# A change to a kernel

A Trainium2 kernel in raw Bass. Each change is traced through the code before it is run; then its result is given, and at the end why.

## The inputs

The reference program's inputs, by name, type and shape:

~~~text
L0_attn_x: float32 [4, 1024, 256]
L0_attn_norm1_w: float32 [256]
L0_attn_Wx: float32 [256, 256]
L0_attn_Wy: float32 [256, 256]
L0_attn_conv_w: float32 [4, 256]
L0_attn_conv_b: float32 [256]
L0_attn_Wi: float32 [256, 256]
L0_attn_Wa: float32 [256, 256]
L0_attn_lam: float32 [256]
L0_attn_Wo: float32 [256, 256]
L0_attn_norm2_w: float32 [256]
L0_attn_Wg: float32 [256, 1024]
L0_attn_Wu: float32 [256, 1024]
L0_attn_Wd: float32 [1024, 256]
L0_ffn_W1: float32 [256, 1024]
L0_ffn_b1: float32 [1024]
L0_ffn_W2: float32 [1024, 256]
L0_ffn_b2: float32 [256]
~~~

## The kernel

This version passes the check below. Parts that the changes do not touch are left out, as marked.

~~~python
from contextlib import ExitStack
import concourse.bass as bass
from concourse import mybir
FP32 = mybir.dt.float32
FP32R = mybir.dt.float32r
ACT = mybir.ActivationFunctionType
ALU = mybir.AluOpType
P = 128
T = 512
TT = T // P
TAPS = 4
LOOKBACK = TAPS - 1
# ... lines 13 to 21 left out
def griffin_mlp_kernel(nc, x, norm1_w, Wx, Wy, conv_w, conv_b, Wi, Wa, lam, Wo, norm2_w, Wg, Wu, Wd,
                       W1, b1, W2, b2, out):
    B, S, D = x.shape
# ... lines 25 to 34 left out
    with ctx:
# ... lines 36 to 163 left out
        BLOCKWISE = 3
# ... lines 165 to 259 left out
        uT_hi_ready = sem("uT_hi_ready")
        uT_lo_ready = sem("uT_lo_ready")
# ... lines 262 to 268 left out
        s1_ready = sem("s1_ready")
# ... lines 270 to 299 left out
        def _(sync):
# ... lines 301 to 318 left out
            def move_t(c):
                sync.wait_ge(t_blocks_ready, KD * (c - BLOCKWISE + 1))
# ... lines 321 to 326 left out
            def move_u(c):
                sync.wait_ge(u_blocks_ready, KD * (c - BLOCKWISE + 1))
# ... lines 329 to 347 left out
            for c in range(2, CHUNKS):
# ... lines 349 to 358 left out
                if c >= BLOCKWISE:
# ... lines 360 to 378 left out
        def _(pe):
# ... lines 380 to 434 left out
                for h in range(2):
                    for m in range(KD):
                        if m == 0 and h == 1:
                            pe.wait_ge(vecs_ready, 1)
                        cols = first_span(h)
                        for k in range(KD):
                            if m == 0:
                                pe.wait_ge(first_tT_ready[h], k + 1)
                            last = nc.tensor.matmul(psum[2 * m + h][:, 0:cols.stop - cols.start],
                                                    raw_weight("x")[:, k, m * P:(m + 1) * P],
                                                    first_tT[0][:, k, cols], start=(k == 0), stop=(k == KD - 1))
                        last.then_inc(half_wx_done if h == 0 else wx_done, 1)
            def second_x(m, k):
                pe.wait_ge(second_tT_ready[k], 1)
                if k == 0:
                    pe.wait_ge(tanh_i_ready, KD)
                last = raw_step(psum[MIX + m][:, :], "x", m, k, first_tT[1])
                if k == KD - 1:
                    last.then_inc(wx_done, 1)
            def half_step(bank, n, k, h, moving):
                for m in range(KD):
                    last = nc.tensor.matmul(pair_bank(bank, h)[:, m, :], raw_weight(n)[:, k, m * P:(m + 1) * P],
                                            moving[:, k, half(h)], start=(k == 0 and m == 0), stop=(k == KD - 1),
                                            skip_group_check=True)
                return last
            def first_gates(h):
                pe.wait_ge(w_loaded["a"], DMA)
                pe.wait_ge(w_loaded["i"], DMA)
                steps = [("a", 0), ("i", 0), ("a", 1), ("i", 1)] if h == 0 else [("a", 0), ("a", 1), ("i", 0), ("i", 1)]
                for n, k in steps:
                    pe.wait_ge(half_taps_added if h == 0 else taps_added, taps_done(0, LOOKBACK - 1, k))
                    last = half_step(SECOND if n == "a" else MIX, n, k, h, xb)
                    if k == KD - 1:
                        last.then_inc(wa_done if n == "a" else wi_done, 1)
            def first_y(h):
                for k in range(KD):
                    last = half_step(DOWN, "y", k, h, first_tT[0])
                last.then_inc(wy_done, 1)
            def first_out(q):
                pe.wait_ge(tanh_a_ready, q + 1)
                pe.wait_ge(hy_ready, q + 1)
                for k in range(KD):
                    for tt in (2 * q, 2 * q + 1):
                        last = nc.tensor.matmul(half_bank(SECOND, tt), gy[:, k, toks(tt)], raw_weight("o")[:, k, :],
                                                start=k == 0 and tt % 2 == 0, stop=k == KD - 1,
                                                skip_group_check=True)
                last.then_inc(wo_done, 1)
            def mix_x(c, ms=range(KD)):
                pe.wait_ge(tT_lo_ready, 2 * (c - 2) + 2)
                for m in ms:
                    if c != BLOCKWISE:
                        pe.wait_ge(h1_ready, 2 * (c - 1) + m + 1)
                    product(psum[MIX + m][:, :], "x", m, tT_hi, tT_lo).then_inc(wx_done, 1)
            def mix_decay(c, bank=MIX):
                pe.wait_ge(xb_lo_ready, 2 * (c - 1) + 2)
                for m in range(KD):
                    product(psum[bank + m][:, :], "a", m, mT_hi, mT_lo).then_inc(wa_done, 1)
            def mix_input(c, bank=MIX):
                for m in range(KD):
                    if bank == MIX:
                        pe.wait_ge(tanh_a_ready, 2 * c + m + 1)
                    product(psum[bank + m][:, :], "i", m, mT_hi, mT_lo).then_inc(wi_done, 1)
            def mix_y(c, bank=MIX):
                for m in range(KD):
                    if bank == MIX:
                        pe.wait_ge(tanh_i_ready, 2 * c + m + 1)
                    product(psum[bank + m][:, :], "y", m, tT_hi, tT_lo).then_inc(wy_done, 1)
            def mix_out(c, bank=MIX, qs=range(PAIRS)):
                pe.wait_ge(hy_lo_ready, 2 * (c - 1) + 2)
                for tt in range(2 * qs[0], 2 * qs[-1] + 2):
                    for k in range(KD):
                        last = product_by_tokens(half_bank(bank, tt), "o", k, mT_hi[:, k, toks(tt)],
                                                 mT_lo[:, k, toks(tt)], k == 0 and tt % 2 == 0, k == KD - 1)
                    if tt % 2:
                        last.then_inc(wo_done, 1)
            def transpose_u(c):
                pe.wait_ge(u_ready, u_tiles(c))
                transposed(normed, uT_done)
            def first_transpose_x1():
                pe.wait_ge(x1_ready, TT)
# ... lines 515 to 532 stand in the diff
                    pe.wait_ge(gu_ready, r)
                elif r >= 2:
                    pe.wait_ge(gelu_ready, r if r in (KH - 1, KH) or r > FROM else r - 1)
                    if r > FROM:
# ... lines 537 to 543 stand in the diff
                last.then_inc(gate_done, 1)
            def up(r):
                m = r % KH
                if r == 0:
                    split_done("u")
                if r > PACED:
                    pe.wait_ge(gelu_ready, r)
                    pe.wait_ge(hid_hi_ready, r - LAG_UP)
                elif r >= 2:
                    pe.wait_ge(gu_ready, r if r in (KH - 1, KH) or r > FROM else r - 1)
                    if r > FROM:
                        pe.wait_ge(hid_hi_ready, 2 * (r - FROM))
                product(up_bank(r)[:, :], "u", m, uT_hi, uT_lo).then_inc(up_done, 1)
            def down(r):
                c, m = divmod(r, KH)
                pe.wait_ge(gu_lo_ready, r + 1)
                if r == 0:
                    pe.wait_ge(gy_ready, 2 * KD)
                elif m == 0:
                    pe.wait_ge(s1_ready, 2 * c)
                for tt in range(TT):
                    last = product_by_tokens(half_bank(DOWN, tt), "d", m, gu_hi[:, r % SLOTS, toks(tt)],
                                             gu_lo[:, r % SLOTS, toks(tt)], m == 0 and tt % 2 == 0, m == KH - 1)
                last.then_inc(d_done, 1)
            def step_up(i):
                q, m = divmod(i, KH)
                if m == 0:
                    pe.wait_ge(x1T_lo_ready, 2 * LAST + q + 1)
                if i < 2:
                    pe.wait_ge(hid_hi_ready, UNITS - KH - 1 + i)
                elif i == 3:
                    pe.wait_ge(x1T_lo_ready, 2 * LAST + 2)
                elif i >= 4:
                    pe.wait_ge(step_hi_ready, i - 3)
                cols = slice(m * P, (m + 1) * P)
                for k in range(KD):
                    nc.tensor.matmul(step_bank(i), w_hi["1"][:, k, cols], x1T_hi[:, k, half(q)], start=(k == 0),
                                     stop=False)
                    nc.tensor.matmul(step_bank(i), w_hi["1"][:, k, cols], x1T_lo[:, k, half(q)], start=False,
                                     stop=False)
                    last = nc.tensor.matmul(step_bank(i), w_lo["1"][:, k, cols], x1T_hi[:, k, half(q)], start=False,
                                            stop=(k == KD - 1))
                last.then_inc(step_w1_done, 1)
            def step_tile(i, tt):
                m = i % KH
                at = step_cols(i).start + tt % 2 * P
                first = m == 0 and tt in (0, TT - 1)
                return product_by_tokens(last_sum(tt), "2", m, hid_hi[:, i % SLOTS, at:at + P],
                                         hid_lo[:, i % SLOTS, at:at + P], first, m == KH - 1)
            def step_down(i):
                pe.wait_ge(step_lo_ready, i + 1)
                if i == 0:
                    pe.wait_ge(s1_ready, 2 * CHUNKS)
                if i == KH:
                    pe.wait_ge(s2_ready, 2 * LAST)
                for tt in (0, 1) if i < KH else (2, 3):
                    last = step_tile(i, tt)
                last.then_inc(step_e_done, 1)
            def last_second():
                for w in range(UNITS - LAG_UP, UNITS - KH):
                    mlp_up(w)
                    mlp_down(w - 1)
                for q in range(PAIRS):
                    pe.wait_ge(x1_ready, TT * LAST + 2 * q + 2)
                    for tt in (2 * q, 2 * q + 1):
                        for f in range(KD):
                            last = nc.tensor.transpose(pair_bank(MIX, q)[:, f, (tt % 2) * P:(tt % 2 + 1) * P],
                                                       rows[LAST % 2][:, tt, f * P:(f + 1) * P], ident[:, :])
                    last.then_inc(x1T_done, 1)
                mlp_down(UNITS - KH - 1)
                for i in range(STEPS - 2):
                    step_up(i)
                    if i == 2:
                        pe.wait_ge(b2_added, TT * LAST + 1)
                        pe.wait_ge(s1_ready, 2 * CHUNKS)
                        nc.tensor.matmul(last_sum(2), ident[:, :], rows[LAST % 2][:, 2, :], start=True, stop=False,
                                         skip_group_check=True)
                    if i >= 2:
                        step_down(i - 2)
                step_up(STEPS - 2)
# ... lines 624 to 767 left out
        def _(act):
# ... lines 769 to 828 left out
            def split_t_hi(c):
                act.wait_ge(t_blocks_moved, OFF_MOVES * (c - BLOCKWISE + 1))
                act.wait_ge(t_diagonal_placed, GROUPS * (c - BLOCKWISE + 1))
# ... lines 832 to 834 left out
            def move_u(c):
                act.wait_ge(u_blocks_ready, KD * (c - BLOCKWISE + 1))
                for i, j in OFF_DIAGONAL[:ACT_MOVES]:
                    move_block(act, flat(u_blocks), flat(u_raw), u_blocks_moved, i, j)
            def split_last_u_hi():
                for f in range(KD):
                    act.wait_ge(uT_done, 2 * BLOCKWISE + f + 1)
                    nc.scalar.activation(uT_hi[:, f, :], psum[MIX + f][:, :], ACT.Copy).then_inc(uT_hi_ready, 1)
            def split_u_hi(c):
                act.wait_ge(up_done, KH * c)
                act.wait_ge(u_blocks_moved, OFF_MOVES * (c - BLOCKWISE + 1))
                act.wait_ge(u_diagonal_placed, GROUPS * (c - BLOCKWISE + 1))
                for f in range(KD):
                    nc.scalar.activation(uT_hi[:, f, :], u_raw[:, f, :], ACT.Copy).then_inc(uT_hi_ready, 1)
# ... lines 849 to 865 left out
            def conv_start(c, m):
# ... lines 867 to 869 left out
                if c >= BLOCKWISE:
# ... lines 871 to 910 left out
            def gelu_y(c, bank=MIX):
# ... lines 912 to 917 left out
                for m in range(KD):
                    act.wait_ge(wy_done, 2 * c + m + 1)
                    dst, projected = gy[:, m, :], psum[bank + m][:, :]
                    if c >= BLOCKWISE:
# ... lines 922 to 947 left out
            def gelu_gate(r):
# ... lines 949 to 952 left out
                if KH * BLOCKWISE <= r < KH * LAST:
# ... lines 954 to 1000 left out
            def first_period(r):
# ... lines 1002 to 1033 left out
                if r == 7:
# ... lines 1035 to 1038 left out
                    split_hi_by_pairs(uT_hi, n, SECOND, uT_done, uT_hi_ready)
            def round_of(r):
# ... lines 1041 to 1082 left out
                for w in second_units(r):
                    relu(w)
                    if w == 2:
                        split_hi(uT_hi, uT_done, uT_hi_ready, n)
# ... lines 1087 to 1150 left out
            split_hi_by_pairs(uT_hi, 0, GATE, uT_done, uT_hi_ready)
# ... lines 1152 to 1172 left out
        def _(dve):
# ... lines 1174 to 1191 left out
            def split_u_lo(c):
                for f in range(KD):
                    dve.wait_ge(uT_hi_ready, 2 * c + f + 1)
                    transposes = u_raw[:, f, :] if c < LAST else psum[MIX + f][:, :]
                    nc.vector.tensor_tensor(uT_lo[:, f, :], transposes, uT_hi[:, f, :].bitcast(FP32),
                                            ALU.subtract).then_inc(uT_lo_ready, 1)
            def transpose_x1_blocks(c):
                if c + 1 < BLOCKWISE:
                    dve.wait_ge(uT_done, 2 * (c + 2))
                elif c + 1 == LAST:
                    dve.wait_ge(uT_done, 2 * BLOCKWISE + 2)
                else:
                    dve.wait_ge(u_blocks_ready, KD * (c + 2 - BLOCKWISE))
# ... lines 1205 to 1332 left out
            def statistics(c, i, q, sum_ready):
                row = rows[c % 2]
                dve.wait_ge(sum_ready, 2 * c + q + 1)
                if c >= 1:
                    dve.wait_ge(ve_done[i], 2 * c)
                for tt in (2 * q, 2 * q + 1):
                    nc.vector.bn_stats(ln_stats[i][:, tt, :], row[:, tt, :]).then_inc(bn_done[i], 1)
                for tt in (2 * q, 2 * q + 1):
                    dve.wait_ge(bn_done[i], 4 * c + tt + 1)
                    last = nc.vector.bn_aggr(ln_mv[i][:, tt, :], ln_stats[i][:, tt, :])
                last.then_inc(mv_done[i], 1)
# ... lines 1344 to 1355 left out
            def first_sum(c):
# ... lines 1357 to 1363 left out
                for q in range(PAIRS):
                    nc.vector.tensor_tensor(pair_of(rows[c % 2], q), psum[DOWN + q][:, :], pair_of(h1[c % 2], q),
                                            ALU.add).then_inc(s1_ready, 1)
# ... lines 1367 to 1373 left out
            def gate_times_up(r):
# ... lines 1375 to 1377 left out
                if KH * BLOCKWISE <= r < KH * LAST:
# ... lines 1379 to 1428 left out
            def first_period(r):
# ... lines 1430 to 1471 left out
                if r == 7:
                    add_mix(n, 1)
                    split_lo(tT_lo, tT_hi, tT_hi_ready, tT_lo_ready, 0, bank=SECOND)
                    first_sum(0)
                    split_lo_by_pairs(uT_lo, uT_hi, 1, SECOND, uT_hi_ready, uT_lo_ready)
            def round_of(r):
                p, m = divmod(r, KH)
                n, f, s = p + 1, p - 1, p - 2
                mixing, first, second = n < CHUNKS, 0 <= f < CHUNKS, 0 <= s < CHUNKS
                if r == KH + 4 or m == 1 and f >= 1 and first:
                    normalise(f, 0, 0, x1_ready)
                    normalise(f, 0, 1, x1_ready)
                if r == KH + 4:
                    weight_lo("2", ks=[1])
                if r == FROM:
                    split_lo(x1T_lo, x1T_hi, x1T_hi_ready, x1T_lo_ready, f)
                if first and by_blocks(f):
                    if m == 1:
                        transpose_x1_blocks(f)
                    if m == 3 and not mixing:
                        split_x1_lo(f)
                if m == 4 and second:
                    second_sum(s)
                if m == 5 and mixing and p == 1:
                    scan_both(n)
                if m == (7 if p == 1 else 6) and mixing:
                    for q in range(PAIRS):
                        add_mix(n, q)
                if m == 6 and second:
                    statistics(s, 1, 0, s2_ready)
                    statistics(s, 1, 1, s2_ready)
                if m == 5 and mixing and p >= 2:
                    hy_lo(n)
                if units(r):
                    gate_times_up(r)
                if m == 5 and p >= 2 and n < LAST:
                    transpose_blocks(n + 1)
                if m == 6 and p >= 2 and n < LAST:
                    transpose_u_blocks(n)
                if m == 7 and p >= 2 and n < LAST:
                    split_t_lo(n + 1)
                if m == 7 and n == LAST:
                    split_u_lo(n)
                if mixing:
                    if r == 2 * KH:
                        split_t_lo(n)
                    if r == KH:
                        convolve_half(n, 0, 0)
                    if r == KH + 1:
                        convolve_half(n, 1, 0)
                    if m == 1 and p >= 2:
                        convolve(n, 0)
                    if m == 2:
                        xb_lo(n)
                    if m == 4:
                        gated_input(n)
                    if m == 5 and p == 1:
                        gated(n)
                    if r == FROM:
                        hy_lo(n)
                if units(r):
                    gate_lo(r)
                if m == 3 and mixing and first and by_blocks(f):
                    split_x1_lo(f)
                if m == 7 and mixing and p >= 2 and n < LAST:
                    split_u_lo(n)
                if m == 7 and second:
                    normalise(s, 1, 0, out_ready)
                    normalise(s, 1, 1, out_ready)
                if mixing:
                    if r == KH:
                        convolve_half(n, 0, 1)
                    if r == KH + 1:
                        convolve_half(n, 1, 1)
                        convolve(n, 2)
                    if m == 1 and p >= 2:
                        convolve(n, 1)
                        convolve(n, 2)
                    if m == 4:
                        room(n)
                        if p >= 2:
                            scan_both(n)
# ... lines 1554 to 1561 stand in the diff
                for w in second_units(r):
                    hidden_lo(w)
# ... lines 1564 to 1569 stand in the diff
                if r == KH + 3:
                    statistics(0, 0, 0, s1_ready)
                    statistics(0, 0, 1, s1_ready)
                    weight_lo("1", ks=[1])
                    weight_lo("2", ks=[0])
            steps = 0
            def lam_stepped(ins):
                nonlocal steps
                steps += 1
                ins.then_inc(lam_step, 1)
                dve.wait_ge(lam_step, steps)
            for q in range(PAIRS):
                first_norm_t(q)
            dve.wait_ge(vecs_ready, 1)
            dve.wait_ge(tT_done, 1)
            for f in range(KD):
                nc.vector.tensor_scalar(first_tT[0][:, f, half(0)], pair_bank(MIX, 0)[:, f, :], vec("n1", f), None,
                                        ALU.mult).then_inc(first_tT_ready[0], 1)
            dve.wait_ge(lam_exp, 1)
            lam_stepped(nc.vector.tensor_scalar(z, e, 2.0, None, ALU.add))
            lam_stepped(nc.vector.reciprocal(s, z))
            lam_stepped(nc.vector.tensor_tensor(s, s, e, ALU.mult))
            lam_stepped(nc.vector.tensor_tensor(z, s, s, ALU.mult))
            lam_stepped(nc.vector.tensor_scalar(poly, z, series[4], None, ALU.mult))
            lam_stepped(nc.vector.scalar_tensor_tensor(poly, poly, series[3], z, ALU.add, ALU.mult))
            for c in (2, 1):
                lam_stepped(nc.vector.scalar_tensor_tensor(poly, poly, series[c], z, ALU.add, ALU.mult))
            for h in range(2):
                for m in range(KD):
                    first_convolve(m, h)
            first_square(0)
            first_gated_input(0)
            first_square(1)
            dve.wait_ge(tT_done, 4)
            nc.vector.tensor_scalar(first_tT[1][:, 0, :], psum[GATE][:, :], vec("n1", 0), None,
                                    ALU.mult).then_inc(second_tT_ready[0], 1)
            first_gated_input(1)
            first_scan_input(0)
            for m in range(KD):
                first_scan(0, m)
            first_scan_input(1)
            first_gated(0)
            for m in range(KD):
                first_scan(1, m)
            first_gated(1)
            add_mix(0, 0, bank=SECOND)
            weight_lo("g", "n2", ks=[0])
            add_mix(0, 1, bank=SECOND)
            weight_lo("g", "n2", ks=[1])
            dve.wait_ge(h_ready, 2)
            for m in range(KD):
                nc.vector.tensor_copy(h_last[:, m:m + 1], xv[:, m, T - 1:T]).then_inc(h_saved, 1)
            dve.wait_ge(tT_done, 4)
            for tt in (0, 1, 3):
                dve.wait_ge(rms2_rstd, tt // 2 + 1)
                nc.vector.tensor_scalar(normed[:, tt, :], h1[0][:, tt, :], rstd2[:, tt:tt + 1], None,
                                        ALU.mult).then_inc(first_u_ready, 1)
            split_lo_by_pairs(uT_lo, uT_hi, 0, GATE, uT_hi_ready, uT_lo_ready)
            weight_lo("u", "n2")
            weight_lo("d", ks=[0])
            convolve_half(1, 0, 0)
            for r in range(KH):
                first_period(r)
            for r in range(KH, UNITS):
                round_of(r)
            dve.wait_ge(d_done, UNITS)
            dve.wait_ge(xh_ready, 2 * LAST)
            dve.wait_ge(out_stored[LAST % 2], LAST // 2 * PAIRS * DMA)
            for q in range(PAIRS):
                nc.vector.tensor_tensor(pair_of(rows[LAST % 2], q), psum[DOWN + q][:, :], pair_of(h1[LAST % 2], q),
                                        ALU.add).then_inc(s1_ready, 1)
                if q == 1:
                    hidden_lo(UNITS - LAG_UP)
                statistics(LAST, 0, q, s1_ready)
            normalise(LAST, 0, 0, x1_ready)
            hidden_lo(UNITS - LAG_UP + 1)
            normalise(LAST, 0, 1, x1_ready)
            hidden_lo(UNITS - LAG_UP + 2)
            for q in range(PAIRS):
                dve.wait_ge(x1T_hi_ready, 2 * LAST + q + 1)
                nc.vector.tensor_tensor(x1T_lo[:, :, half(q)], pair_bank(MIX, q),
                                        x1T_hi[:, :, half(q)].bitcast(FP32), ALU.subtract).then_inc(x1T_lo_ready, 1)
            for i in range(STEPS):
# ... lines 1653 to 1655 left out
                if i in (3, 4):
                    statistics(LAST - 1, 1, i - 3, s2_ready)
                if i in (5, 6):
                    normalise(LAST - 1, 1, i - 5, out_ready)
                if i == 10:
                    dve.wait_ge(step_e_done, KH)
                    dve.wait_ge(b2_added, TT * CHUNKS)
                    total = pair_of(rows[LAST % 2], 0)
                    nc.vector.tensor_tensor(total, psum[DOWN][:, :], total, ALU.add).then_inc(s2_ready, 1)
                if i == 11:
                    statistics(LAST, 1, 0, s2_ready)
                if i == 13:
                    normalise(LAST, 1, 0, out_ready)
            for tt in (2, 3):
                last_tile_statistics(tt)
            for tt in (2, 3):
                last_tile_norm(tt)
        @block.gpsimd
        def _(pool):
            def first_rms(c, ss, squared, ms_done, rstd, rstd_ready):
                for q in range(PAIRS):
                    tiles = slice(2 * q, 2 * q + 2)
                    pool.wait_ge(squared, 2 * c + q + 1)
                    nc.gpsimd.tensor_scalar(rstd[:, tiles], ss[:, tiles], 1.0 / D, RMS_EPS, ALU.mult,
                                            ALU.add).then_inc(ms_done, 1)
                    pool.wait_ge(ms_done, 2 * c + q + 1)
                    nc.gpsimd.tensor_tensor(rstd[:, tiles], rstd[:, tiles], minus_half[:, tiles],
                                            ALU.pow).then_inc(rstd_ready, 1)
            def rms(count, ss, squared, ms_done, rstd, rstd_ready):
                pool.wait_ge(squared, count)
                nc.gpsimd.tensor_scalar(rstd[:, :], ss[:, :], 1.0 / D, RMS_EPS, ALU.mult,
                                        ALU.add).then_inc(ms_done, 1)
                pool.wait_ge(ms_done, count)
                nc.gpsimd.tensor_tensor(rstd[:, :], rstd[:, :], minus_half[:, :], ALU.pow).then_inc(rstd_ready, 1)
            def norm_t(c):
                if c == 1:
                    pool.wait_ge(tT_done, 2)
                else:
                    pool.wait_ge(wy_done, 2 * c)
                pool.wait_ge(rms1_rstd, x_squares(c))
                for tt in range(TT):
                    dst = flat(t_raw)[:, tt * D:(tt + 1) * D] if c >= BLOCKWISE else normed[:, tt, :]
                    nc.gpsimd.tensor_scalar(dst, xs[c % 2][:, tt, :], rstd1[:, tt:tt + 1], 0.0,
                                            ALU.mult, ALU.add).then_inc(t_ready, 1)
            def head(c):
                if c >= 1:
                    pool.wait_ge(hy_ready, 2 * c)
                if c % 2 == 0:
                    nc.gpsimd.memset(xv[:, :, 0:LOOKBACK], 0.0).then_inc(xhead_ready, 1)
                else:
                    if c == 1:
                        pool.wait_ge(xraw_ready, 2)
                    else:
                        pool.wait_ge(xtail_saved, c - 1)
                    nc.gpsimd.tensor_copy(xv[:, :, 0:LOOKBACK], xtail[:, :, :]).then_inc(xhead_ready, 1)
            def tail(c):
                pool.wait_ge(xhead_ready, c + 1)
                pool.wait_ge(xraw_ready, 2 * c + 2)
                nc.gpsimd.tensor_copy(xtail[:, :, :], xv[:, :, T:T + LOOKBACK]).then_inc(xtail_saved, 1)
            def norm_u(c):
                rms(h1_squares(c), ss2, h1_squared, rms2_ms, rstd2, rms2_rstd)
                if c <= BLOCKWISE:
                    pool.wait_ge(uT_done, 2 * c)
                else:
                    pool.wait_ge(u_blocks_ready, KD * (c - BLOCKWISE))
                if by_blocks(c - 2):
                    pool.wait_ge(x1_blocks_moved, MOVES * (c - 2))
                pool.wait_ge(rms2_rstd, h1_squares(c))
                for tt in range(TT):
                    nc.gpsimd.tensor_scalar(normed[:, tt, :], h1[c % 2][:, tt, :], rstd2[:, tt:tt + 1], 0.0,
                                            ALU.mult, ALU.add).then_inc(u_ready, 1)
            def place_u_diagonal(c):
                pool.wait_ge(u_blocks_ready, KD * (c - BLOCKWISE + 1))
                for i in range(GROUPS):
                    nc.gpsimd.tensor_copy(blocks_at(flat(u_raw), i, i),
                                          blocks_at(flat(u_blocks), i, i)).then_inc(u_diagonal_placed, 1)
                    pool.wait_ge(u_diagonal_placed, GROUPS * (c - BLOCKWISE) + i + 1)
            def place_t_diagonal(c):
                pool.wait_ge(t_blocks_ready, KD * (c - BLOCKWISE + 1))
                for i in range(GROUPS):
                    nc.gpsimd.tensor_copy(blocks_at(flat(t_raw), i, i),
                                          blocks_at(flat(t_blocks), i, i)).then_inc(t_diagonal_placed, 1)
# ... lines 1738 to 1744 stand in the diff
                    nc.gpsimd.tensor_tensor(total, total, pair_of(xs[c % 2], q), ALU.add).then_inc(xh_ready, 1)
            def ln_scale(c, i, q):
                pool.wait_ge(mv_done[i], 2 * c + q + 1)
                pair_rstd = ln_rstd[i][:, 2 * q:2 * q + 2]
                nc.gpsimd.tensor_scalar(pair_rstd, ln_mv[i][:, 2 * q:2 * q + 2, 1], 1.0, LN_EPS, ALU.mult,
                                        ALU.add).then_inc(ve_done[i], 1)
                pool.wait_ge(ve_done[i], 2 * c + q + 1)
                nc.gpsimd.tensor_tensor(pair_rstd, pair_rstd, minus_half[:, 0:2],
                                        ALU.pow).then_inc(ln_rstd_ready[i], 1)
            def add_b2(c):
                row = rows[c % 2]
                if by_blocks(c):
                    pool.wait_ge(x1_blocks_ready, KD * c)
                else:
                    pool.wait_ge(x1T_done, KD if c == 0 else 2 * KD)
                for tt in (2, 0, 1, 3) if c == LAST else range(TT):
                    nc.gpsimd.tensor_tensor(row[:, tt, :], row[:, tt, :], b2_rows[:, :],
                                            ALU.add).then_inc(b2_added, 1)
            def gate_hi(r):
                pool.wait_ge(gu_ready, r + 1)
                if r >= SLOTS:
                    pool.wait_ge(d_done, r - SLOTS + 1)
                nc.gpsimd.tensor_scalar(gu_hi[:, r % SLOTS, :], gu_raw[:, r % SLOTS, :], 1.0, 0.0, ALU.mult,
                                        ALU.add).then_inc(gu_hi_ready, 1)
            def round_of(r):
                p, m = divmod(r, KH)
                n, f, s = p + 1, p - 1, p - 2
                mixing, first, second = n < CHUNKS, 0 <= f < CHUNKS, 0 <= s < CHUNKS
                if p == 0:
                    gate_hi(r)
                    if r == 5:
                        rms(x_squares(2), ss1, x_squared, rms1_ms, rstd1, rms1_rstd)
                    if r == 7:
                        first_rms(n, ss2, h1_squared, rms2_ms, rstd2, rms2_rstd)
                        add_x_h1(n)
                    return
                if mixing:
                    if m == 0:
                        head(n)
                    if m == 1:
                        tail(n)
                if mixing and m == (7 if p == 1 else 6):
                    norm_u(n)
                if r < UNITS:
                    gate_hi(r)
                if (r == FROM or m == 5 and p >= 2) and n < LAST:
                    place_t_diagonal(n + 1)
                if m == 6 and p >= 2 and n < LAST:
                    place_u_diagonal(n)
                if (r == KH + 3 or m == 0 and f >= 1) and first:
                    for q in range(PAIRS):
                        ln_scale(f, 0, q)
                if m == 4 and p >= 2 and n + 1 < CHUNKS:
                    norm_t(n + 1)
                if m == 6 and second:
                    for q in range(PAIRS):
                        ln_scale(s, 1, q)
                if (r == FROM or m == 3 and f >= 1) and first:
                    add_b2(f)
                if mixing:
                    if n + 1 < CHUNKS:
                        if m == 2:
                            rms(x_squares(n + 1), ss1, x_squared, rms1_ms, rstd1, rms1_rstd)
                        if r == KH + 5:
                            norm_t(n + 1)
                    if m == 7:
                        add_x_h1(n)
            nc.gpsimd.memset(ident[:, :], 0.0).then_inc(ident_zero, 1)
            nc.gpsimd.memset(minus_half[:, :], -0.5)
            nc.gpsimd.memset(ln_eps[:, :], LN_EPS).then_inc(ln_eps_ready, 1)
            nc.gpsimd.memset(rms_eps[:, :], RMS_EPS).then_inc(rms_eps_ready, 1)
            pool.wait_ge(ident_zero, 1)
            nc.gpsimd.affine_select(out=ident[:, :], in_=ident[:, :], compare_op=ALU.not_equal, fill=1.0,
                                    base=0, pattern=[[-1, P]], channel_multiplier=1).then_inc(ident_ready, 1)
            head(0)
            pool.wait_ge(lam_exp, 1)
            nc.gpsimd.tensor_scalar(above, lams, 0.0, -0.5 * C_CONST, ALU.max, ALU.mult).then_inc(lam_last_steps, 1)
            pool.wait_ge(lam_step, LAM_STEPS)
            nc.gpsimd.tensor_scalar(poly, poly, -C_CONST, -C_CONST * series[0], ALU.mult,
                                    ALU.add).then_inc(lam_last_steps, 1)
# ... lines 1825 to 1865 left out
~~~

## The check

Each version is built for the chip and then run in the instruction-level simulator with its race detector on. The run must end, and the outputs must be finite and agree with the reference within bounds. A version can fail by a data race, a semaphore race, a deadlock, NaN or inf, wrong values, a read of memory that it has not written, or a refusal by the build. The simulator fills memory that was never written with NaN and refuses most reads of bytes that still belong to an earlier tile.

## Change 1, to the kernel above

~~~diff
--- before.py
+++ after.py
@@ -515,18 +515,17 @@
                 pe.wait_ge(gy_ready, 2 * 2 + 2)
                 transposed(rows[0], x1T_done)
             def high_half_first(dst, c):
+                by_pairs = c < 2
                 for k in range(KD):
-                    pe.wait_ge(uT_hi_ready, 2 * c + k + 1)
+                    pe.wait_ge(uT_hi_ready, 2 * c + (2 if by_pairs else k + 1))
                     nc.tensor.matmul(dst, w_hi["g"][:, k, 0:P], uT_hi[:, k, :], start=(k == 0), stop=False)
                     nc.tensor.matmul(dst, w_lo["g"][:, k, 0:P], uT_hi[:, k, :], start=False, stop=False)
                 for k in range(KD):
-                    pe.wait_ge(uT_lo_ready, 2 * c + k + 1)
+                    pe.wait_ge(uT_lo_ready, 2 * c + (2 if by_pairs else k + 1))
                     last = nc.tensor.matmul(dst, w_hi["g"][:, k, 0:P], uT_lo[:, k, :], start=False, stop=(k == KD - 1))
                 return last
             def gate(r):
                 c, m = divmod(r, KH)
-                if m == 0 and c < BLOCKWISE:
-                    pe.wait_ge(uT_lo_ready, 2 * c + 2)
                 if r == 1:
                     pe.wait_ge(h1_ready, 2)
                 elif r > PACED:
@@ -537,7 +536,7 @@
                         pe.wait_ge(hid_hi_ready, 2 * (r - FROM) - 1)
                 if r == 0:
                     split_done("g")
-                if m == 0 and c >= BLOCKWISE:
+                if m == 0:
                     last = high_half_first(gate_bank(r)[:, :], c)
                 else:
                     last = product(gate_bank(r)[:, :], "g", m, uT_hi, uT_lo)
@@ -1554,8 +1553,8 @@
                             gated(n)
                 if m == 0 and f >= 1 and first:
                     first_sum(f)
-                    statistics(f, 0, 0, s1_ready)
                     if r > PACED:
+                        statistics(f, 0, 0, s1_ready)
                         statistics(f, 0, 1, s1_ready)
                 if r == FROM:
                     transpose_blocks(n + 1)
@@ -1564,6 +1563,7 @@
                     if w == 2:
                         split_lo(uT_lo, uT_hi, uT_hi_ready, uT_lo_ready, n)
                     if w == 4:
+                        statistics(f, 0, 0, s1_ready)
                         statistics(f, 0, 1, s1_ready)
                 if r == KH + 2:
                     weight_lo("1", ks=[0])
@@ -1738,7 +1738,7 @@
                     pool.wait_ge(t_diagonal_placed, GROUPS * (c - BLOCKWISE) + i + 1)
             def add_x_h1(c):
                 pool.wait_ge(u_ready, u_tiles(c))
-                if c >= BLOCKWISE:
+                if c >= 2:
                     pool.wait_ge(uT_lo_ready, 2 * c + 2)
                 for q in range(PAIRS):
                     total = pair_of(h1[c % 2], q)
~~~

### Trace

1. The diff, hunk by hunk.
 - Hunk 1, PE `high_half_first`: adds `by_pairs = c < 2`. For c 0 and 1, both loops wait for `2 * c + 2` on `uT_hi_ready` and `uT_lo_ready`.
 - Hunk 1, PE `gate`: removes `if m == 0 and c < BLOCKWISE: pe.wait_ge(uT_lo_ready, 2 * c + 2)`.
 - Hunk 2, PE `gate`: every `m == 0` unit now takes `high_half_first` into `gate_bank(r)`; before, only c >= 3 did.
 - Hunks 3 and 4, DVE `round_of`: where r <= PACED, `statistics(f, 0, 0, s1_ready)` moves from after `first_sum(f)` to the `w == 4` place. It touches `ln_stats[0]`, `ln_mv[0]`, `bn_done[0]` and `mv_done[0]`.
 - Hunk 5, Pool `add_x_h1`: c = 2 now also waits `uT_lo_ready` >= 6.

2. Counts in `high_half_first`.
 - c = 0 waits for 2 on both semaphores, and c = 1 waits for 4. The by-pairs splits (`split_hi_by_pairs(uT_hi, 0, GATE, ...)`, and the one with `n, SECOND` at r = 7) give one increment per token pair by their use. A matmul over all 512 tokens needs both pairs for every k, so 2c+2 is right.
 - c = 2 waits 5, then 6, with one increment per f. `split_hi` and `split_lo` have bodies left out, but `split_u_hi` and `split_last_u_hi` show the per-f form.
 - The lo loop of c = 0 waits `uT_lo_ready` >= 2 before it reads `uT_lo`, so operand data is ordered.
 - The accumulation has `start` on the first k and `stop` on the last lo matmul, with w_hi·hi, w_lo·hi and w_hi·lo each once per k. That is a complete group of six. `w_lo["g"]` is covered by `split_done("g")`, which stays ahead of the call at r = 0.

3. The removed wait had another effect: it held the first write to `gate_bank(r)` until DVE had finished every `uT_lo` subtraction. Where do those subtractions read?
 - For c = 0, ACT runs `split_hi_by_pairs(uT_hi, 0, GATE, uT_done, uT_hi_ready)`.
 - DVE runs `split_lo_by_pairs(uT_lo, uT_hi, 0, GATE, uT_hi_ready, uT_lo_ready)`.
 - The transposes of chunk 0 therefore sit in the two GATE pair banks. DVE reads them there after the matching `uT_hi_ready` increment, subtracting hi from the PSUM value as the printed `x1T_lo` code does with `pair_bank(MIX, q)`.
 - Does `gate_bank(0)` lie in those banks? Its definition is left out, so the printed waits must decide.

4. Which bank is `gate_bank(0)`?
 - `gate(1)` waits `h1_ready` >= 2. That semaphore belongs to `add_mix(0, q, bank=SECOND)`, which reads SECOND, so `gate_bank(1)` is in SECOND.
 - `gate(r)` for early r >= 2 waits `gelu_ready` >= r - 1, meaning unit r-2 has been consumed. Two sets therefore alternate.
 - At r = 7 and 8 the wait tightens to r. Chunk 1's transposes occupy SECOND at r = 7, so units 6, 7 and 8 must share the other set.
 - Even units are in that other set. `up(0)` and `up(1)` carry no bank wait of their own, which fits a gate bank and an up bank per set.
 - MIX holds the mixing products, DOWN is written by `down`, and SECOND is the odd set. With eight banks the even set is the GATE pair, as the name says. `gate_bank(0)` is one of the two banks DVE reads.

5. What now orders gate(0)'s write after DVE's read?
 - On PE the first matmul follows `split_done("g")` and `pe.wait_ge(uT_hi_ready, 2)`.
 - `split_done("g")` can at most cover `weight_lo("g", ...)`. DVE issues both of those before `split_lo_by_pairs(uT_lo, uT_hi, 0, GATE, ...)`, so it says nothing about the later subtraction.
 - `uT_hi_ready` >= 2 says that ACT has read both banks. DVE's subtractions start from the same increments, so they run beside the matmul.
 - The signal that they carry themselves is `uT_lo_ready`, and PE waits for it only in the second loop, after four matmuls have written the bank.
 - Concretely, after ACT's second increment both `uT_hi_ready` waits are open. PE issues the k = 0 matmul with `start=True` into the bank while DVE may still have pair 0 or pair 1 to subtract.
 - The Trainium skill's PSUM page says that a TensorE write and a VectorE read on one bank and quadrant at once raise a collision, and that the hardware neither arbitrates nor stalls. Even without overlap, DVE could read gate sums in place of transposes. The suspicion stands: this is an unordered PSUM write against a read.

6. c = 1 and c = 2, for the same hazard.
 - c = 1: the transposes are in SECOND, and gate(8) is in the even set by step 4. The early matmuls do not touch the source. gate(9) in SECOND follows on PE after the `uT_lo_ready` >= 4 wait. This closes.
 - c = 2: `split_lo` is called without a bank; its default is left out. The override `bank=SECOND` elsewhere and `split_last_u_hi` point to MIX, which is not a gate bank. `mix_x(3)` skips `h1_ready`, but if it follows gate(16) it still follows the full `uT_lo_ready` >= 6 wait inside that gate.

7. Statistics move. Is anything starved?
 - The waits `2 * (r - FROM)` imply two second units per round from FROM. `w == 2` must serve chunk 2 (round 15) and `w == 4` must serve f = 1 (round 16), giving FROM = 14.
 - For f = 1, `statistics(1, 0, 0)` now runs just ahead of `statistics(1, 0, 1)`, and `bn_done` still goes 5, 6, 7, 8 in order.
 - Pool reaches `ln_scale(1, 0, q)` after `gate_hi(16)`, so a later `mv_done` does not hold back the gate that DVE's `gate_lo(16)` consumes. Pool already needed the q = 1 statistics from `w == 4`. `normalise(1, 0, q)` comes at m = 1, a round later.
 - f >= 2 has r = 24 and up, above PACED, and is done at once. Whether an unseen ACT line needs pair 0 earlier cannot be settled from the printed code.

8. `add_x_h1(2)` on Pool at r = 15 waits `uT_lo_ready` >= 6. `norm_u(2)` and `gate_hi(15)` precede it on Pool, so u_ready is given and DVE's `gate_lo(15)` can pass. DVE then reaches `split_lo` at `w == 2`. No cycle appears, and the wait only strengthens an order.

9. Weighing. Counts, group flags, the statistics move and the Pool wait close, apart from left-out lines. The fault is at gate(0): the removed `uT_lo_ready` wait was the release of the GATE banks, and the replacement `uT_hi_ready` wait does not cover DVE's read. The missing order holds on every schedule and is met early. Wrong values would only be its consequence. The remaining doubt is the unseen `gate_bank`. The forecast is a data race on a PSUM bank between PE and DVE.

Verdict before the run: it fails with a data race (chance of passing: 12 in 100).

### Result

The version failed with a data race.

~~~text
PsumBankConflict: PSUM bank conflict (core 0): PE WRITE(psum0) and the earlier DVE READ(psum0) both use PSUM bank 0, partitions 0-31, and nothing orders them: the earlier instruction is DVE instruction #53 and engine PE is only synchronized with DVE instructions through #52.
Prior Instruction I-5586 : DVE TensorTensor wait:S[uT_hi_ready]>=1 out=[dt.float32r@uT_lo_set:[[1024, 128], [512, 2], [1, 256]]] in=[dt.float32@psum0_set:[[512, 128], [1, 512]], dt.float32@uT_hi_set:[[1024, 128], [512, 2], [1, 256]]] op=AluOpType.subtract  update:S[uT_lo_ready]++1
Current Instruction I-454 :  PE Matmult wait:S[uT_hi_ready]>=2 out=[dt.float32@psum0_set:[[512, 128], [1, 512]]] in=[dt.float32r@uT_hi_set:[[1024, 128], [1, 512]], dt.float32r@w_g_hi_set:[[2048, 128], [1, 128]]] start_tensor_calc=True stop_tensor_calc=False tile_size=(128, 128) tile_position=(0, 0) 
~~~

## Trying a fix

Step 5 found this: DVE #53, the subtraction released by `uT_hi_ready` >= 1, reads `psum0`, and PE's `start=True` matmul overwrites it after `uT_hi_ready` >= 2. The repair tried here restores `uT_lo_ready` >= 2 before that first write, for unit 0 alone.

~~~diff
--- before.py
+++ after.py
@@ -537,4 +537,5 @@
                 if r == 0:
                     split_done("g")
+                    pe.wait_ge(uT_lo_ready, 2)
                 if m == 0:
                     last = high_half_first(gate_bank(r)[:, :], c)
~~~

Both subtractions of chunk 0 end before the first gate matmul, so bank 0 and its partner are free. The passing kernel had the same wait, and its producers do not depend on this gate, so no new cycle arises. Units 8 and 16 still start on the high half. The remaining risk is there: a left-out bank choice or `mix_x(3)` placement may have leaned on the removed wait, or the moved statistics may lack an order. Chance of passing: 80 in 100.

The patched version passed the check.

The run confirms that `pe.wait_ge(uT_lo_ready, 2)` at unit 0 cures the fault; the patched version was not run on a chip. The patch gives up the overlap of unit 0's high-half matmuls with DVE's subtractions, and makes the chunk 0 waits in `high_half_first` redundant. Sending unit 0 through `product` behind that wait would also do. The forecast's risks at units 8 and 16 were guesses at left-out lines; they did not appear, but no run tested those hunks alone.

## Why change 1 failed

A wait that releases a matmul's operands does not by itself release its destination bank: the first write must also be ordered after the last read of what the bank held. The rule comes from the bank's reuse, transposes first and gate sums next. In the passing kernel `pe.wait_ge(uT_lo_ready, 2 * c + 2)` at the head of `gate` gave both orders.

A run on a chip would go wrong too if the accesses met: by the Trainium skill's page on PSUM, the run ends with an error and colliding readers mostly get wrong data. If the write came first without meeting the read, DVE would subtract from gate sums, as step 5 says. No chip run is shown.

The trace in hindsight. The forecast was right, and step 5 decided it. The message also settles the doubt over `gate_bank(0)`, which step 4 inferred from waits because its definition is left out.

Recounted: the waits 2, 4 and 5 then 6 hold, and four matmuls precede the first `uT_lo_ready` wait.

Step 6 rested on the left-out default bank of `split_lo`, and step 7 on a derived FROM = 14 and on unseen ACT lines. The patched version still takes `high_half_first` for every chunk and leaves the statistics move and the Pool wait alone, so its pass supports those closings without proving the inferred banks.

To carry over. When a matmul is started earlier by dropping or delaying a semaphore wait, check whether that wait also marked the end of another engine's read of the destination PSUM bank; a wait that covers only the matmul's operands does not order that write.
